# A change to a kernel

A Trainium2 kernel in raw Bass. Each change is traced through the code before it is run; then its result is given, and at the end why.

## The inputs

From the reference program:

~~~python
kernel_name = 'mk_decoder_postln_d4_seqx_r4_945b3a'
~~~

The reference program's inputs, by name, type and shape:

~~~text
x: float32 [16, 128, 256]
ctx_1024: float32 [16, 128, 256]
L0_attn_qkv_w: float32 [256, 768]
L0_attn_qkv_b: float32 [768]
L0_attn_out_w: float32 [256, 256]
L0_attn_out_b: float32 [256]
L0_attn_proj: float32 [16, 16, 64]
L0_xattn_Wq: float32 [256, 256]
L0_xattn_Wk: float32 [256, 256]
L0_xattn_Wv: float32 [256, 256]
L0_ffn_ln1_w: float32 [256]
L0_ffn_ln1_b: float32 [256]
L0_ffn_in_proj_w: float32 [768, 256]
L0_ffn_in_proj_b: float32 [768]
L0_ffn_out_proj_w: float32 [256, 256]
L0_ffn_out_proj_b: float32 [256]
L0_ffn_ln2_w: float32 [256]
L0_ffn_ln2_b: float32 [256]
L0_ffn_router_w: float32 [8, 256]
L0_ffn_w1: float32 [8, 256, 512]
L0_ffn_w2: float32 [8, 512, 256]
L1_attn_norm_w: float32 [256]
L1_attn_Wq: float32 [256, 256]
L1_attn_Wk: float32 [256, 128]
L1_attn_Wv: float32 [256, 128]
L1_attn_Wo: float32 [256, 256]
L1_attn_gate: float32 []
L1_attn_log_temperature: float32 []
L1_xattn_w: float32 [1, 1, 256]
L1_xattn_u: float32 [1, 1, 256]
L1_ffn_wr: float32 [256]
L1_ffn_br: float32 []
L1_ffn_W1: float32 [8, 256, 1024]
L1_ffn_b1: float32 [8, 1024]
L1_ffn_W2: float32 [8, 1024, 256]
L1_ffn_b2: float32 [8, 256]
L2_attn_qkv_w: float32 [256, 768]
L2_attn_c1: float32 []
L2_attn_c2: float32 []
L2_attn_conv1_w: float32 [4, 1, 3]
L2_attn_gn_g: float32 [4]
L2_attn_gn_b: float32 [4]
L2_attn_conv2_w: float32 [1, 4, 3]
L2_attn_conv2_b: float32 [1]
L2_attn_ch_w1: float32 [256, 64]
L2_attn_ch_b1: float32 [64]
L2_attn_ch_w2: float32 [64, 256]
L2_attn_ch_b2: float32 [256]
L2_attn_proj_w: float32 [256, 256]
L2_attn_proj_b: float32 [256]
L2_xattn_Wq: float32 [256, 256]
L2_xattn_bq: float32 [256]
L2_xattn_Wk: float32 [256, 256]
L2_xattn_bk: float32 [256]
L2_xattn_Wv: float32 [256, 256]
L2_xattn_bv: float32 [256]
L2_xattn_Wo: float32 [256, 256]
L2_xattn_bo: float32 [256]
L2_ffn_router_w: float32 [8, 256]
L2_ffn_router_bias: float32 [8]
L2_ffn_sw1: float32 [256, 512]
L2_ffn_sw3: float32 [256, 512]
L2_ffn_sw2: float32 [512, 256]
L2_ffn_ew1: float32 [8, 256, 256]
L2_ffn_ew2: float32 [8, 256, 256]
L3_attn_in_proj_w: float32 [1024, 256]
L3_attn_conv_w: float32 [512, 1, 4]
L3_attn_conv_b: float32 [512]
L3_attn_x_proj_w: float32 [544, 512]
L3_attn_dt_proj_w: float32 [512, 512]
L3_attn_dt_proj_b: float32 [512]
L3_attn_A_log: float32 [512, 16]
L3_attn_D: float32 [512]
L3_attn_out_proj_w: float32 [256, 512]
L3_ffn_k0: bool [512, 1024]
L3_ffn_k1: bool [1024, 1024]
L3_ffn_k2: bool [1024, 256]
L3_ffn_s0: float32 []
L3_ffn_s1: float32 []
L3_ffn_s2: float32 []
~~~

## The kernel

This version passes the check below. Parts that the changes do not touch are left out, as marked.

~~~python
from contextlib import ExitStack
import concourse.bass as bass
from concourse import mybir
F32 = mybir.dt.float32
BF16 = mybir.dt.bfloat16
F32R = mybir.dt.float32r
I32 = mybir.dt.int32
U8 = mybir.dt.uint8
ALU = mybir.AluOpType
ACT = mybir.ActivationFunctionType
AX_X = mybir.AxisListType.X
P = 128
# ... lines 13 to 23 left out
SEQUENCES = 16
GROUPS = 4
ROWS = SEQUENCES * P
TILE_ROWS = {"l0_ffn_experts": 128, "l1_ffn": 128, "l2_ffn": 256}
def tile_count(name, top_k):
    return ROWS * top_k // TILE_ROWS[name] + EXPERTS - 1
TILE_COUNTS = {"l0_ffn_experts": tile_count("l0_ffn_experts", 2), "l1_ffn": tile_count("l1_ffn", 1),
               "l2_ffn": tile_count("l2_ffn", 2)}
MOST_TILES = max(TILE_COUNTS.values())
SPARE_ROWS = max(TILE_COUNTS[name] * TILE_ROWS[name] for name in TILE_COUNTS)
# ... lines 34 to 45 left out
class Net:
    def __init__(self, nc, cx, mid, params, cols, consts):
        self.nc, self.cx, self.params, self.cols = nc, cx, params, cols
        def sb(name, shape, dt=F32):
            return cx.enter_context(nc.sbuf_tensor(name, shape, dt))
# ... lines 51 to 68 left out
        self.before = sb("earlier_expert", [P, EXPERTS * EXPERTS])
# ... lines 70 to 78 left out
        self.banks = [self.psum[:, i, :] for i in range(8)]
# ... lines 80 to 82 left out
    def keep_running(self, pe, bank, n):
        for _ in range(n):
            pe.matmul(bank, self.identb[:], self.mates_q[:].rearrange("p a k -> p (a k)"), start=True, stop=True)
# ... lines 86 to 112 left out
def transposes(pe, net, src, banks, done, src_ready=None, before=0):
# ... lines 114 to 135 left out
    def __init__(self, net, signals, banks=(0, 1)):
        self.net, self.banks = net, banks
        self.var_ready, self.rstd_ready, self.x_ready, self.xT_in_psum = signals
    def run_dve(self, dve, chain, add, g=0):
        net, nc = self.net, self.net.nc
# ... lines 141 to 156 left out
        net, nc = self.net, self.net.nc
# ... lines 158 to 165 left out
        net = self.net
# ... lines 167 to 170 left out
def load_table(net, func, bias=0.0):
# ... lines 172 to 194 left out
        self.net, self.rstd_ready = net, rstd_ready
# ... lines 196 to 212 left out
def slots_act(net, to, src, func, u, own, bias=None):
# ... lines 214 to 225 left out
        self.net = net
# ... lines 227 to 232 left out
        net.stage = stage
# ... lines 234 to 241 left out
        net = self.net
# ... lines 243 to 256 left out
        net = self.net
# ... lines 258 to 283 left out
class Heads16:
# ... lines 285 to 287 left out
    def __init__(self, net, sub, signals, masked, scale, first, pieces, by_act, steps=STEPS, fill={}, ahead=None):
        self.STEPS, self.ahead = steps, ahead
        self.fill = fill
        self.net, self.masked, self.scale, self.first, self.pieces = net, masked, scale, first, pieces
# ... lines 292 to 327 left out
    def take_slots(self, to, src, func, u, own, bias=None):
# ... lines 329 to 358 left out
    def run_pe(self, pe, work):
        net, done = self.net, 0
# ... lines 361 to 377 left out
        for k in range(self.STEPS):
# ... lines 379 to 402 left out
            if ("max", k) in self.fill:
                self.wait_taken(pe, done - 1)
                net.keep_running(pe, net.banks[7], self.fill["max", k])
# ... lines 406 to 453 left out
        net, nc = self.net, self.net.nc
# ... lines 455 to 527 left out
        self.net = net
# ... lines 529 to 622 left out
        self.net, self.banks, self.by_act = net, banks, by_act
# ... lines 624 to 643 left out
def l0_attn(net, prefetch):
# ... lines 645 to 662 left out
    with ExitStack() as sub:
# ... lines 664 to 682 left out
        with nc.Block() as block:
# ... lines 684 to 693 left out
            def _(pe):
# ... lines 695 to 725 left out
                def fill(name, n):
                    side.wait_room(pe, name)
                    net.keep_running(pe, side.bank(name), n)
# ... lines 729 to 997 left out
def l0_ffn_attention(net, prefetch):
    nc = net.nc
    w = net.weights("l0_ffn_attention")
    wq, wk, wv, wo = (tiles(w[n], FT) for n in ("wq", "wk", "wv", "wo"))
    with ExitStack() as sub:
        sig = net.signals(26)
        h_root, h_ready, xb_ready, x1_ready, base_ready, rstd_ready, x_ready, dve_steps = sig[14:22]
        shifted_ready, weighed = sig[22:24]
        router = tiles(net.weights("l0_ffn_experts")["router"], FT)
        net.weights("l0_ffn_attention")
        route = net.routing
        route.begin(sig[24:26])
        table_ready = net.signals(27)[26]
        def pieces(k):
            g, b = divmod(k, NB)
            turned = [("h", g + 2, i) for i in range(2)] if b == 3 and g + 2 < GROUPS else []
            return output_beside(k) + project_beside(k) + turned + route_beside(k)
        first = [("h", 0, 0), ("h", 0, 1)] + FIRST_PIECES + [("h", 1, 0), ("h", 1, 1)]
        heads = Heads16(net, sub, sig[:14], True, DH ** -0.5, first, pieces,
                        lambda name: name[0] in "kq" or name[0] in "hcx" and name[2] == 0, ROUTED_STEPS)
        sb = net.scratch(sub)
        mx, total = sb("logit_max", [P, SEQUENCES]), sb("exp_sum", [P, SEQUENCES])
        prob, chosen, ranks = (sb(n, [P, NB, EXPERTS]) for n in ("prob", "chosen", "ranks"))
        greater, equal = (sb(n, [P, NB, EXPERTS, EXPERTS], BF16) for n in ("greater", "equal"))
        key_rows = net.ctx_room[0][:].rearrange("p b d -> p (b d)")[:, 0:T]
        before, after = Norms(net, sb, "h", h_root), Norms(net, sb, "x", rstd_ready)
        cT = tiles(net.r[:].rearrange("p b d -> p (b d)"), FT)
        normed = net.normed_all
        last = NB * (GROUPS - 1)
        with nc.Block() as block:
            @block.sync
            def _(sp):
                prefetch(sp)
                sp.wait_ge(table_ready, 1)
                load_first_tiles(sp, net, "l0_ffn_experts")
            @block.tensor
            def _(pe):
                pe.wait_ge(net.ready["l0_ffn_attention"], 16)
                def turn(out, src, g, f):
                    for b in range(NB):
                        mm = pe.transpose(out[:, seq(b)], src[:, b, f * P:(f + 1) * P], net.ident[:])
                    return mm
                def work(out, kind, g, i, parts):
                    xT = net.xT_all[:, g, :, :]
                    if kind in "hx":
                        pe.wait_ge(h_ready if kind == "h" else x_ready, NB * (g + 1))
                        return turn(out, normed[:, NB * g:NB * (g + 1), :], g, i)
                    if kind == "c":
                        pe.wait_ge(heads.context_ready, NB * (g + 1))
                        return turn(out, heads.context, g, i)
                    if kind == "k":
                        if i == 0:
                            heads.wait_taken(pe, heads.number["h", g, 1])
                        return project(pe, out, wk, xT, i, of=parts)
                    if kind == "q":
                        return project(pe, out, wq, xT, i, of=parts)
                    if kind == "logits":
                        if g == 0:
                            pe.wait_ge(net.ready["l0_ffn_experts"], 16)
                        heads.wait_taken(pe, heads.number["x", g, 1])
                        return logits_pe(pe, out, xT, router)
                    if kind == "keys":
                        heads.wait_taken(pe, heads.number["logits", g, 0])
                        return turn_logits_pe(pe, net, out, key_rows)
                    if kind == "count":
                        return route.count_pe(pe, out, of_group(g))
                    if kind == "y" and i == 0:
                        heads.wait_taken(pe, heads.number["c", g, 1])
                    for b in (2 * i + part for part in parts):
                        to = out[:, (b % 2) * D:(b % 2 + 1) * D]
# ... lines 1068 to 1073 stand in the diff
                act.wait_ge(net.ready["l0_ffn_attention"], 16)
                def take(src, kind, g, i):
                    if kind == "k":
                        return heads.take_slots(heads.kT[g % 2], src, ACT.Identity, i, w["own"], w["bk"])
                    if kind == "q":
                        return heads.take_slots(heads.qT[g % 2], src, ACT.Identity, i, w["own"], w["bq"])
                    if kind == "c":
                        return nc.scalar.copy(cT[:, 0, :], src)
                    ln = "ln1" if kind == "h" else "ln2"
                    return nc.scalar.activation(net.xT_all[:, g, 0, :], src, ACT.Identity,
                                                scale=w[ln + "_w"][:, 0:1], bias=w[ln + "_b"][:, 0:1])
                def rest(k):
                    for g in routed_in(k - 1, "shift"):
                        act.wait_ge(shifted_ready, g + 1)
                        nc.scalar.activation(prob[:], prob[:], ACT.Exp).then_inc(weighed, 1)
                heads.run_act(act, take, rest)
            @block.vector
            def _(dve):
                chain = Chain(dve, dve_steps)
                def take(src, kind, g, i):
                    if kind == "v":
                        bias = w["bv"].rearrange("p (h d) -> p h d", h=NH).unsqueeze(1)
                        return nc.vector.tensor_tensor(heads.v_heads(g, i),
                                                       src.rearrange("p (b h d) -> p b h d", b=2, h=NH),
                                                       bias.broadcast_to([P, 2, NH, DH]), ALU.add)
                    if kind == "y":
                        x1 = normed[:, NB * g + 2 * i:NB * g + 2 * i + 2, :]
                        dve.wait_ge(xb_ready, g + 1)
                        return nc.vector.tensor_tensor(x1, x1, src.rearrange("p (b d) -> p b d", b=2), ALU.add)
                    if kind == "c":
                        return nc.vector.tensor_copy(cT[:, 1, :], src)
                    if kind == "logits":
                        return nc.vector.tensor_copy(key_rows[0:EXPERTS, :], src[0:EXPERTS, :])
                    if kind == "keys":
                        return nc.vector.tensor_copy(prob[:].rearrange("p b e -> p (b e)"), src[:, 0:NB * EXPERTS])
                    if kind == "count":
                        return route.take_dve(src, of_group(g))
                    ln = "ln1" if kind == "h" else "ln2"
                    return nc.vector.tensor_scalar(net.xT_all[:, g, 1, :], src, w[ln + "_w"][:, 1:2],
                                                   w[ln + "_b"][:, 1:2], ALU.mult, ALU.add)
                def shift(g):
                    heads.wait_taken(dve, heads.number["keys", g, 0])
                    chain(nc.vector.reduce_max(mx[:, of_group(g)], prob[:], AX_X))
                    nc.vector.tensor_tensor(prob[:], prob[:], mx[:, of_group(g)].unsqueeze(2).broadcast_to(
                        [P, NB, EXPERTS]), ALU.subtract).then_inc(shifted_ready, 1)
                def choose(g):
                    of, tt = of_group(g), nc.vector.tensor_tensor
                    dve.wait_ge(weighed, g + 1)
                    chain(nc.vector.reduce_sum(total[:, of], prob[:], AX_X))
                    chain(nc.vector.reciprocal(total[:, of], total[:, of]))
                    chain(tt(prob[:], prob[:], total[:, of].unsqueeze(2).broadcast_to([P, NB, EXPERTS]), ALU.mult))
                    ranks_dve(net, chain, prob[:], greater[:], equal[:])
                def mark(g):
                    of, tt = of_group(g), nc.vector.tensor_tensor
                    mark_dve(net, chain, chosen[:], greater[:], equal[:], ranks[:])
                    chain(tt(route.gates[:, of, :], prob[:], chosen[:], ALU.mult))
                    chain(nc.vector.tensor_copy(route.mask[:, of, :], chosen[:]))
                    route.sofar_dve(chain, of)
                def place(g):
                    heads.wait_taken(dve, heads.number["count", g, 0])
                    route.slots_dve(chain, of_group(g))
                    if g == GROUPS - 1:
                        route.table_dve(chain)
                        nc.vector.engine_nop().then_inc(table_ready, 1)
                def first_norm(g):
                    dve.wait_ge(net.x_back[0][g], 16 * NB)
                    for n in range(NB * g, NB * (g + 1)):
                        before.take(chain, n, net.x_all[:, n, :])
                    before.root(chain, g)
                def rest(k):
# ... lines 1144 to 1231 left out
class Routing:
    def __init__(self, net, sb, name, top_k):
        self.net, self.top_k, self.cols = net, top_k, EXPERT_COLS[name]
        self.tiles, self.tile = TILE_COUNTS[name], TILE_ROWS[name]
# ... lines 1236 to 1240 left out
        self.slot = [sb(f"slot{k}", [P, SEQUENCES]) for k in range(top_k)]
        self.slot_no = [sb(f"slot_number{k}", [P, SEQUENCES], I32) for k in range(top_k)]
        self.weight = [sb(f"slot_gate{k}", [P, SEQUENCES]) for k in range(top_k)]
# ... lines 1244 to 1251 left out
        self.scattered = net.scattered
        self.rows_moved = net.rows_moved
        net.rows_moved += top_k
    def begin(self, signals):
        self.mask_ready, self.slots_ready = signals
# ... lines 1257 to 1274 left out
        out, before = from_tile(self.sofar[:, r - 1, :], 0)
        pe.matmul(out, ones, before, start=True, stop=False)
# ... lines 1277 to 1289 left out
    def slots_dve(self, chain, of):
# ... lines 1291 to 1294 left out
        if self.top_k == 1:
            chain(nc.vector.reduce_sum(self.slot[0][:, of], rank, AX_X))
            nc.vector.tensor_copy(self.slot_no[0][:, of], self.slot[0][:, of]).then_inc(self.slots_ready, 1)
# ... lines 1298 to 1303 left out
        nc.vector.tensor_copy(self.slot_no[0][:, of], low).then_inc(self.slots_ready, 1)
# ... lines 1305 to 1314 left out
        net, nc = self.net, self.net.nc
        tt, ts = nc.vector.tensor_tensor, nc.vector.tensor_scalar
        need, upto, part = self.need[:], self.upto[:], self.part[:]
        chain(ts(upto, self.counts[:], 1.0 / self.tile, (self.tile - 1.0) / self.tile, ALU.mult, ALU.add))
        floor_dve(nc, chain, need, upto, self.whole[:], part)
        chain(nc.vector.tensor_copy(upto, need))
        for k in (1, 2, 4):
            chain(nc.vector.tensor_copy(part, upto))
            chain(tt(upto[:, k:], part[:, k:], part[:, 0:EXPERTS - k], ALU.add))
        shape = [P, self.tiles, EXPERTS]
        number = net.tile_no[:, 0:self.tiles]
        chain(tt(self.past[0], number.unsqueeze(2).broadcast_to(shape), upto.unsqueeze(1).broadcast_to(shape),
                 ALU.is_ge))
        chain(nc.vector.reduce_sum(self.expert[:], self.past[0], AX_X))
        chain(tt(self.past[1], self.past[0], need.unsqueeze(1).broadcast_to(shape), ALU.mult))
        chain(nc.vector.reduce_sum(self.first[:], self.past[1], AX_X))
        chain(tt(self.first[:], number, self.first[:], ALU.subtract))
        chain(ts(self.first[:], self.first[:], float(self.tile), None, ALU.mult))
        chain(ts(self.row[:], self.expert[:], float(ROWS), None, ALU.mult))
        chain(tt(self.row[:], self.row[:], self.first[:], ALU.add))
        chain(nc.vector.tensor_copy(self.table[:, 0, :], self.row[:]))
        chain(ts(self.expert[:], self.expert[:], EXPERTS - 1.0, float(self.cols), ALU.min, ALU.mult))
        chain(nc.vector.tensor_copy(self.table[:, 1, :], self.expert[:]))
    def scatter_pool(self, pool, source, of, blocks=None):
        net, nc = self.net, self.net.nc
        if self.round(of) == 1:
            pool.wait_ge(net.slots_zeroed, 16 * (EXPERTS + 1))
        pool.wait_ge(self.slots_ready, self.round(of))
        for n in blocks or range(of.start, of.stop):
            for k in range(self.top_k):
                nc.gpsimd.indirect_dma_start(
                    net.slots_dram, bass.IndirectOffsetOnAxis(ap=self.slot_no[k][:, n:n + 1], axis=0),
                    source[:, n, :], None).then_inc(self.scattered, 16)
ROWS_AHEAD_OF_BLOCK = 2
FIRST_READY = {"l0_ffn_experts": 16, "l1_ffn": 48}
BEHIND_ROWS = {"l0_ffn_experts": 16, "l1_ffn": 32}
def first_weights(net, name):
    room = net.xT_all[:].rearrange("p g f t -> p (g f t)")
    if name == "l0_ffn_experts":
        return [(room[:, 2048 * t:2048 * (t + 1)], None) for t in range(2)]
    if name == "l1_ffn":
        return [(room[:, 0:4096], net.ctx_room[0][:].rearrange("p b d -> p (b d)")[:, 0:8 + D])]
    return []
def first_rows(net, name):
    if name in FIRST_READY:
        return [net.ctx_room[0][:, 2 + t:3 + t, :] for t in range(ROWS_AHEAD_OF_BLOCK)]
    return []
def load_first_tiles(sp, net, name):
    route, params, cols = net.routing, net.params[name + "_experts"], EXPERT_COLS[name]
    rooms = first_weights(net, name)
    def place_of(t):
        return sp.value_load(route.table[0:1, 1, t:t + 1], min_val=0, max_val=(EXPERTS - 1) * cols)
    both, biases = rooms[0]
    n = both.shape[1]
    at = place_of(0)
    if biases is None:
        sp.dma_start(both, params[:, bass.ds(at, n)]).then_inc(net.first_weights, 16)
    else:
        sp.dma_start(both[:, 0:n // 2], params[:, bass.ds(at, n // 2)]).then_inc(net.first_weights, 16)
        sp.dma_start(biases, params[:, n:][:, bass.ds(at, cols - n)]).then_inc(net.first_weights, 16)
    at_row = [sp.value_load(route.table[0:1, 0, t:t + 1], min_val=0,
                            max_val=EXPERTS * ROWS + (route.tiles - 1) * route.tile)
              for t in range(ROWS_AHEAD_OF_BLOCK)]
    sp.wait_ge(net.scattered, 16 * SEQUENCES * (route.rows_moved + route.top_k))
    for t, room in enumerate(first_rows(net, name)):
        sp.dma_start(room, net.slots_dram[bass.ds(at_row[t], route.tile), :].rearrange(
            "(j p) d -> p j d", p=P)).then_inc(net.rows_ahead[t], 16)
    if biases is None:
        at = place_of(1)
        sp.dma_start(rooms[1][0], params[:, bass.ds(at, n)]).then_inc(net.behind_rows, 16)
    else:
# ... lines 1386 to 1396 stand in the diff
            self.rows_ahead_ready = BEHIND_ROWS[name]
        self.blocks, self.per_bank = self.tile // P, min(512 // self.tile, n_hidden)
        (self.xT_in_psum, self.xT_ready, self.hidden_in_psum, self.hidden_ready, self.out_in_psum,
         self.out_ready) = signals[4:10]
        self.y_rooms = 2 if self.blocks > 1 else 4
        at = 10 + self.y_rooms
        self.stored, self.x_loaded = signals[10:at], signals[at:at + self.x_rooms]
        self.w_loaded = signals[at + self.x_rooms:at + self.x_rooms + rooms]
        assert len(self.w_loaded) == rooms
        self.scattered, self.gathered = net.scattered, net.gathered
        self.rows_moved = routing.rows_moved
        self.cols = EXPERT_COLS[name]
        self.slot_no, self.weight, self.table = routing.slot_no, routing.weight, routing.table
        sb = net.scratch(sub)
        self.xt = [sb(f"tile_x{i}", [P, self.blocks, D]) for i in range(self.x_rooms)]
        room = sb("tile_weights", [P, rooms * self.cols])
        self.w = [room[:, i * self.cols:(i + 1) * self.cols] for i in range(rooms)]
        self.xT = [sb(f"tile_xT{i}", [P, FT, self.tile]) for i in range(2)]
        self.hidden = [sb(f"hidden{i}", [P, n_hidden, self.tile]) for i in range(2)]
        self.y = [net.r[:, i:i + 1, :] if self.blocks == 1 else sb(f"tile_y{i}", [P, self.blocks, D])
                  for i in range(self.y_rooms)]
    def weights_of(self, t):
        if t < len(self.first):
            return self.first[t]
        room, both = self.w[self.room_of(t)], 2 * self.n * D
        return room[:, 0:both], room[:, both:]
    def room_of(self, t):
        return (t - len(self.first)) % self.rooms
    def x_room(self, t):
        return (t - len(self.rows_ahead)) % self.x_rooms
    def x_of(self, t):
        return self.rows_ahead[t] if t < len(self.rows_ahead) else self.xt[self.x_room(t)][:]
    def w1(self, t):
        return tiles(self.weights_of(t)[0][:, 0:self.n * D], FT)
    def w2(self, t):
        return tiles(self.weights_of(t)[0][:, self.n * D:2 * self.n * D], self.n)
    def b1(self, t, m):
        return self.weights_of(t)[1][:, m:m + 1]
    def b2(self, t):
        return self.weights_of(t)[1][:, self.n:self.n + D]
    def tile_rows(self, row):
        return self.net.slots_dram[bass.ds(row, self.tile), :].rearrange("(j p) d -> p j d", p=P)
    def run_sp(self, sp, at_tile={}):
        net = self.net
        row = {}
        def load_x(t):
            if t >= len(self.rows_ahead) + self.x_rooms:
                sp.wait_ge(self.xT_in_psum, t - self.x_rooms + 1)
            row[t] = sp.value_load(self.table[0:1, 0, t:t + 1], min_val=0,
                                   max_val=EXPERTS * ROWS + (self.tiles - 1) * self.tile)
            if t >= len(self.rows_ahead):
                sp.dma_start(self.x_of(t), self.tile_rows(row[t])).then_inc(self.x_loaded[self.x_room(t)], 16)
        def load_w(t):
            if t < len(self.first):
                return
            if t >= len(self.first) + self.rooms:
                sp.wait_ge(self.out_in_psum, t - self.rooms + 1)
                if self.bias:
                    sp.wait_ge(self.out_ready, t - self.rooms + 1)
            at = sp.value_load(self.table[0:1, 1, t:t + 1], min_val=0, max_val=(EXPERTS - 1) * self.cols)
            sp.dma_start(self.w[self.room_of(t)],
                         net.params[self.name + "_experts"][:, bass.ds(at, self.cols)]).then_inc(
                             self.w_loaded[self.room_of(t)], 16)
        early = min(self.rooms, self.x_rooms)
        load_w(0)
        sp.wait_ge(self.scattered, 16 * SEQUENCES * (self.rows_moved + self.top_k))
        load_x(0)
        for t in range(1, early):
            load_x(t)
            load_w(t)
        for t in range(self.tiles):
            if t + early < self.tiles:
                load_x(t + early)
                load_w(t + early)
            sp.wait_ge(self.out_ready, t + 1)
            sp.dma_start(self.tile_rows(row[t]), self.y[t % self.y_rooms] if self.blocks == 1 else self.y[t % self.y_rooms][:]).then_inc(
                self.stored[t % self.y_rooms], 16)
            if t in at_tile:
                at_tile[t](sp)
    def wait_stored(self, engine):
        for i in range(self.y_rooms):
            engine.wait_ge(self.stored[i], 16 * ((self.tiles - 1 - i) // self.y_rooms + 1))
    def run_pe(self, pe):
        net, units = self.net, self.n // self.per_bank
        per_xT = 1 if self.scale is None else 2
        def turn(t):
            if t < len(self.rows_ahead):
                pe.wait_ge(net.rows_ahead[t], self.rows_ahead_ready)
            else:
                pe.wait_ge(self.x_loaded[self.x_room(t)], 16 * ((t - len(self.rows_ahead)) // self.x_rooms + 1))
            if t >= 2:
                pe.wait_ge(self.xT_ready, per_xT * (t - 1))
            for f in range(FT):
                for j in range(self.blocks):
                    at = f * self.tile + j * P
                    mm = pe.transpose(net.banks[self.XT[t % 2]][:, at:at + P],
# ... lines 1493 to 1498 stand in the diff
                    pe.wait_ge(net.behind_rows, self.behind_rows)
                else:
                    pe.wait_ge(net.first_weights, self.first_ready)
            else:
                pe.wait_ge(self.w_loaded[self.room_of(t)], 16 * ((t - len(self.first)) // self.rooms + 1))
            for m in range(self.n):
                unit, i = t * units + m // self.per_bank, m % self.per_bank
                if i == 0 and unit >= len(self.HIDDEN):
                    pe.wait_ge(self.hidden_ready, unit - len(self.HIDDEN) + 1)
                mm = project(pe, net.banks[self.HIDDEN[unit % len(self.HIDDEN)]][:, i * self.tile:(i + 1) * self.tile],
                             self.w1(t), self.xT[t % 2], m)
                if i == self.per_bank - 1:
                    mm.then_inc(self.hidden_in_psum, 1)
        def out(t):
            pe.wait_ge(self.hidden_ready, units * (t + 1))
            if t >= 2:
                pe.wait_ge(self.out_ready, t - 1)
            if t == 0 and len(self.first) == 1:
                pe.wait_ge(net.behind_rows, self.behind_rows)
            for j in range(self.blocks):
# ... lines 1519 to 1524 stand in the diff
        for t in range(self.tiles):
            if t + 1 < self.tiles:
                hidden(t + 1)
            if t + 2 < self.tiles:
                turn(t + 2)
            out(t)
    def run_act(self, act):
        net, units, per = self.net, self.n // self.per_bank, self.per_bank
        for t in range(self.tiles):
            for u in range(units):
                unit = t * units + u
                act.wait_ge(self.hidden_in_psum, unit + 1)
                bank = net.banks[self.HIDDEN[unit % len(self.HIDDEN)]]
                if self.bias:
                    for i, m in enumerate(range(per * u, per * (u + 1))):
                        ins = net.nc.scalar.activation(self.hidden[t % 2][:, m, :],
                                                       bank[:, i * self.tile:(i + 1) * self.tile], self.func,
                                                       bias=self.b1(t, m))
                else:
                    ins = net.nc.scalar.activation(
                        self.hidden[t % 2][:, per * u:per * (u + 1), :].rearrange("p m n -> p (m n)"),
                        bank[:, 0:per * self.tile], self.func)
                ins.then_inc(self.hidden_ready, 1)
    def run_dve(self, dve):
        net, nc = self.net, self.net.nc
        def take_xT(t):
            dve.wait_ge(self.xT_in_psum, t + 1)
            bank = net.banks[self.XT[t % 2]]
            if self.scale is None:
                nc.vector.tensor_copy(self.xT[t % 2][:].rearrange("p f n -> p (f n)"),
                                      bank[:, 0:FT * self.tile]).then_inc(self.xT_ready, 1)
            else:
                for f in range(FT):
                    nc.vector.tensor_scalar(self.xT[t % 2][:, f, :], bank[:, f * self.tile:(f + 1) * self.tile],
                                            self.scale[0][:, f:f + 1], self.scale[1][:, f:f + 1], ALU.mult,
                                            ALU.add).then_inc(self.xT_ready, 1)
        take_xT(0)
        take_xT(1)
        for t in range(self.tiles):
            if t + 2 < self.tiles:
                take_xT(t + 2)
            dve.wait_ge(self.out_in_psum, t + 1)
            y = self.y[t % self.y_rooms]
            y = y if self.blocks == 1 else y[:]
            if t >= self.y_rooms:
                dve.wait_ge(self.stored[t % self.y_rooms], 16 * (t // self.y_rooms))
            bank = net.banks[self.OUT[t % 2]][:, 0:self.blocks * D].rearrange("p (j d) -> p j d", j=self.blocks)
            if self.bias:
                ins = nc.vector.tensor_tensor(y, bank,
                                              self.b2(t).unsqueeze(1).broadcast_to([P, self.blocks, D]), ALU.add)
            else:
                ins = nc.vector.tensor_copy(y, bank)
            ins.then_inc(self.out_ready, 1)
class Arrival:
    def __init__(self, net, slot_no, weight, rows):
        self.net, self.slot_no, self.weight, self.rows = net, slot_no, weight, rows
        net.first_landed += 16 * len(slot_no)
        self.first_landed = net.first_landed
        for g in range(1, GROUPS):
            net.rows_landed[g] += 16 * NB * len(slot_no)
        self.landed = list(net.rows_landed)
    def run_pool(self, hold):
        net, nc = self.net, self.net.nc
        for n in range(SEQUENCES):
            if n % NB == 0:
                hold(n // NB)
            for k, slot_no in enumerate(self.slot_no):
                nc.gpsimd.indirect_dma_start(
                    self.rows(k, n), None, net.slots_dram,
                    bass.IndirectOffsetOnAxis(ap=slot_no[:, n:n + 1], axis=0)).then_inc(
                        net.gathered[n // NB] if n >= NB else net.first_rows[n], 16)
    def wait_dve(self, dve, n):
        if n < NB:
            dve.wait_ge(self.net.first_rows[n], self.first_landed)
# ... lines 1599 to 1610 left out
        self.net = net
# ... lines 1612 to 1643 left out
def l0_ffn_experts(net, prefetch):
    nc = net.nc
    w = net.weights("l0_ffn_experts")
    with ExitStack() as sub:
# ... lines 1648 to 1650 left out
        homes, route = Homes(net), net.routing
        BROUGHT = net.banks[experts.OUT[0]]
# ... lines 1653 to 1675 left out
    net.homes = homes
# ... lines 1677 to 1683 left out
        self.net, self.rstd_ready = net, rstd_ready
# ... lines 1685 to 1726 left out
def l1_attn(net, prefetch):
# ... lines 1728 to 1730 left out
    with ExitStack() as sub:
# ... lines 1732 to 1752 left out
        arrival = Arrival(net, net.homes.slot_no, net.homes.weight, lambda k, n: rows[k][:, n, :])
        choice = net.weights("l1_ffn")
        net.weights("l1_attn")
        route = net.routing
# ... lines 1757 to 1759 left out
        ROUNDS, COUNT = [of_group(g) for g in range(GROUPS)], 7
# ... lines 1761 to 1766 left out
        with nc.Block() as block:
            @block.sync
            def _(sp):
# ... lines 1770 to 1776 left out
                load_first_tiles(sp, net, "l1_ffn")
            @block.tensor
            def _(pe):
# ... lines 1780 to 1811 left out
                        pe.matmul(net.banks[SCORES[u][j]][:], net.identb[:],
                                  mask[:].rearrange("p a k -> p (a k)"), start=True, stop=True)
                    for a in range(4):
                        b, i = 2 * u + a // 2, a % 2
                        if shift:
                            for j in range(2):
                                r = 4 * b + 2 * i + j
                                pe.matmul(net.banks[SCORES[u][j]][:, seq(a)],
                                          net.ident[0:16, r:r + 1].broadcast_to([16, P]), negT[0:16, :],
                                          start=False, stop=True, skip_group_check=True)
                    for a in range(4):
                        b, i = 2 * u + a // 2, a % 2
                        for j in range(2):
                            rows = slice(HD * j, HD * (j + 1))
                            lt, rt = (i if x == "q" else 2 for x in (lhs_tile, rhs_tile))
                            mm = pe.matmul(net.banks[SCORES[u][j]][:, seq(a)], qkT[rows, lt, seq(b)],
                                           qkT[rows, rt, seq(b)], start=False, stop=True,
                                           skip_group_check=True, tile_position=(HD * j, 0))
                            if a == 3:
                                mm.then_inc(done, 1)
                def scores(g):
                    pe.wait_ge(unitT_ready, 3 * (g + 1))
                    if g:
                        pe.wait_ge(exp_ready, 4 * g)
                    for u in range(2):
                        four(u, "q", "k", net.causal_qk, scores_ready, False)
                def shifted(g):
                    pe.wait_ge(neg_ready, g + 1)
                    pe.transpose(net.banks[NEG_T][0:16, 0:P], mx[:].rearrange("p b i j -> p (b i j)"),
                                 net.ident[:]).then_inc(negT_in_psum, 1)
                    pe.wait_ge(negT_ready, g + 1)
                    for u in range(2):
                        four(u, "k", "q", net.causal_kq, shifted_ready, True)
                def sums(g):
                    following = min(g + 2, GROUPS)
                    pe.wait_ge(ones_ready, 2)
                    pe.wait_ge(unit_ready, NB * following)
                    pe.wait_ge(v_ready, NB * following)
                    if g:
                        pe.wait_ge(r_ready, NB * g)
                    for b in range(NB):
                        if b % 2 == 0:
                            pe.wait_ge(exp_ready, 4 * g + 2 * (b // 2 + 1))
                        for h in range(Q_HEADS):
                            mm = pe.matmul(net.banks[SUMS[b]][:, h * (HD + 1):(h + 1) * (HD + 1)],
                                           probs[:, h // 2, b, h % 2, :], v[g % 2][:, b, h // 2, :],
                                           start=True, stop=True)
                        mm.then_inc(sums_ready, 1)
                def turn_context(g):
                    pe.wait_ge(context_ready, NB * (g + 1))
                    for f in range(FT):
                        for b in range(NB):
                            mm = pe.transpose(net.banks[CT[f]][:, seq(b)], context[:, b, f * P:(f + 1) * P],
                                              net.ident[:])
                        mm.then_inc(cT_in_psum, 1)
                def output(g):
                    pe.wait_ge(cT_ready, 2 * (g + 1))
                    if g:
                        pe.wait_ge(gated, 2 * g)
                    for b in range(NB):
                        project_tokens(pe, half(net, Y, b), contextT, b, wo).then_inc(y_ready, 1)
                def turn_wkv(g):
                    pe.wait_ge(wkv_loaded[g], 16)
                    pe.wait_ge(r_ready, NB * (g + 1))
                    for b in range(NB):
                        for f in range(FT):
                            mm = pe.transpose(half(net, WKV, b)[:, f * P:(f + 1) * P],
                                              net.xT_all[:, g, f, seq(b)], net.ident[:])
                    mm.then_inc(wkv_in_psum, 1)
                def count(i):
# ... lines 1882 to 1889 stand in the diff
                    if g + 1 < GROUPS:
                        turn_x(g + 1)
                    if g:
                        output(g - 1)
                    if g + 1 < GROUPS:
                        qkv(g + 1)
                    shifted(g)
                    sums(g)
                    if g == GROUPS - 1:
# ... lines 1899 to 1904 stand in the diff
                count(1)
                output(GROUPS - 1)
                turn_wkv(GROUPS - 1)
                count(2)
                count(3)
            @block.scalar
            def _(act):
                def take_x(g):
                    for f in range(FT):
                        act.wait_ge(hT_in_psum, 2 * g + f + 1)
                        nc.scalar.activation(net.xT_all[:, g, f, :], net.banks[HT[f]][:], ACT.Copy,
                                             scale=w["norm_w"][:, f:f + 1]).then_inc(hT_ready, 1)
                def take_qkv(g):
                    of = turns.round_of_new(g)
                    turns.wait(act, of)
                    for b in range(NB):
                        act.wait_ge(qkv_in_psum, NB * g + b + 1)
                        if g:
                            act.wait_ge(reduced, NB * (g - 1) + b + 1)
                        nc.scalar.activation(squares[:, b, :, :].rearrange("p h d -> p (h d)"),
                                             net.banks[QKV[b]][:, 0:6 * HD], ACT.Square,
                                             scale=turns.scale(of, turns.RMS, b)).then_inc(squares_ready, 1)
                        if g >= 2 and b == 0:
                            act.wait_ge(sums_ready, NB * (g - 1))
                        nc.scalar.activation(v[g % 2][:, b, :, 0:HD],
                                             net.banks[QKV[b]][:, 6 * HD:].rearrange("p (h d) -> p h d", h=2),
                                             ACT.Copy, scale=turns.scale(of, turns.RMS, b)).then_inc(v_ready, 1)
                def take_unit(g):
                    for k in range(3):
                        act.wait_ge(unitT_in_psum, 3 * g + k + 1)
                        nc.scalar.copy(qkT[:, k, :], net.banks[UNIT_T[k]][:]).then_inc(unitT_ready, 1)
                def exponential(g):
                    if g:
                        act.wait_ge(sums_ready, NB * g)
                    for u in range(2):
                        for j in range(2):
                            act.wait_ge(shifted_ready, 4 * g + 2 * u + j + 1)
                            nc.scalar.activation(
                                probs[:, j, 2 * u:2 * u + 2, :, :].rearrange("p b i q -> p (b i q)"),
                                net.banks[SCORES[u][j]][:], ACT.Exp, scale=temp[:, 0:1]).then_inc(exp_ready, 1)
                def take_context(g):
                    if g:
                        act.wait_ge(y_ready, NB * g)
                    for f in range(FT):
                        act.wait_ge(cT_in_psum, 2 * g + f + 1)
                        nc.scalar.activation(contextT[:, f, :], net.banks[CT[f]][:], ACT.Copy,
                                             scale=w["gate"][:, 0:1]).then_inc(cT_ready, 1)
                def normalise(g, i, kind, done, blocks=range(NB)):
                    turns.wait(act, i)
                    for b in blocks:
                        nc.scalar.activation(x_of(g)[:, b, :], x_of(g)[:, b, :], ACT.Identity,
                                             scale=turns.scale(i, kind, b),
                                             bias=turns.bias(i, kind, b)).then_inc(done, 1)
                def sigmoid(g):
                    act.wait_ge(x1_ready, NB * (g + 1))
                    if g:
                        act.wait_ge(added, g)
                    nc.scalar.activation(gate[:], x_of(g), ACT.Sigmoid).then_inc(gate_ready, 1)
                def arrive(g):
                    normalise(g, turns.round_of_new(g), turns.NEW, arrived)
                act.wait_ge(net.ready["l1_attn"], 16)
                nc.scalar.activation(temp[:], w["log_temperature"], ACT.Exp).then_inc(temp_ready, 1)
                arrive(0)
                take_x(0)
                take_qkv(0)
                arrive(1)
                take_unit(0)
                act.wait_ge(temp_ready, 1)
                for g in range(GROUPS):
                    if g + 1 < GROUPS:
# ... lines 1975 to 1994 left out
            def _(dve):
                chain = Chain(dve, dve_steps)
                tt, ts, stt = nc.vector.tensor_tensor, nc.vector.tensor_scalar, nc.vector.scalar_tensor_tensor
                def arrive(g):
                    dve.wait_ge(net.x_back[1][g], 16)
                    for b in range(NB):
                        x = x_of(g)[:, b, :]
                        arrival.sum_dve(dve, chain, x, x, NB * g + b, lambda x: turns.take(
# ... lines 2003 to 2089 left out
                def place(i):
                    dve.wait_ge(counted, i + 1)
                    route.take_dve(net.banks[COUNT], ROUNDS[i]).then_inc(counts_taken, 1)
# ... lines 2093 to 2100 left out
                for g in range(GROUPS):
# ... lines 2102 to 2112 left out
                    if g == GROUPS - 1:
                        dve.wait_ge(net.ready["l1_ffn"], 16)
# ... lines 2115 to 2137 left out
            def _(pool):
# ... lines 2139 to 2143 left out
                arrival.run_pool(hold)
# ... lines 2145 to 2148 left out
def l1_ffn(net, prefetch):
    nc = net.nc
    with ExitStack() as sub:
        experts = Sparse(net, sub, "l1_ffn", net.signals(24), net.routing, 8, ACT.Relu, rooms=4, bias=True)
# ... lines 2153 to 2169 left out
def l2_attn(net, prefetch):
# ... lines 2171 to 2175 left out
    with ExitStack() as sub:
# ... lines 2177 to 2203 left out
        arrival = Arrival(net, net.routing.slot_no, [], lambda k, n: rows[:, n, :])
# ... lines 2205 to 2209 left out
        with nc.Block() as block:
# ... lines 2211 to 2374 left out
            def _(dve):
                chain = Chain(dve, dve_steps)
                tt, ts, stt = nc.vector.tensor_tensor, nc.vector.tensor_scalar, nc.vector.scalar_tensor_tensor
                def arrive(g):
                    of = slice(NB * g, NB * (g + 1))
                    for n in range(NB * g, NB * (g + 1)):
                        arrival.wait_dve(dve, n)
# ... lines 2382 to 2486 left out
            def _(pool):
                nc.gpsimd.memset(rows_in[:], 0.0)
                nc.gpsimd.memset(act_in[:], 0.0).then_inc(zeros_ready, 1)
                arrival.run_pool(lambda g: None)
# ... lines 2491 to 2614 left out
def l2_ffn(net, prefetch):
# ... lines 2616 to 2618 left out
    with ExitStack() as sub:
# ... lines 2620 to 2623 left out
        route = Routing(net, sb, "l2_ffn", 2)
# ... lines 2625 to 2641 left out
        with nc.Block() as block:
# ... lines 2643 to 2649 left out
            def _(pe):
# ... lines 2651 to 2658 left out
                def gate_and_up(u):
                    g, m = divmod(u, 4)
                    if u == 4:
                        pe.wait_ge(sigmoid_ready, 1)
                        pe.wait_ge(route.slots_ready, 1)
# ... lines 2664 to 2769 left out
def side_work(u):
# ... lines 2771 to 2785 left out
    if g == 0:
        return {12: ("new", 2, 0), 13: ("new", 2, 1), 29: ("new", 3, 0), 31: ("new", 3, 1)}.get(n)
# ... lines 2788 to 2797 left out
        self.net, (self.in_psum, self.steps) = net, signals
# ... lines 2799 to 2814 left out
        net = self.net
# ... lines 2816 to 2819 left out
        net = self.net
# ... lines 2821 to 2832 left out
def l3_decoder(net, prefetch):
# ... lines 2834 to 2861 left out
    with ExitStack() as sub:
# ... lines 2863 to 2888 left out
        net.turn_next = False
# ... lines 2890 to 2892 left out
        def small_room(name, shape):
# ... lines 2894 to 2896 left out
            at = small.get("used", ffn_at)
# ... lines 2898 to 2931 left out
        arrival = Arrival(net, *kept_for_arrival(net), rows_of)
# ... lines 2933 to 2948 left out
        with nc.Block() as block:
            @block.tensor
            def _(pe):
# ... lines 2952 to 3149 left out
                net.keep_running(pe, net.banks[SUMS[0]], 15)
# ... lines 3151 to 3406 left out
            def _(dve):
# ... lines 3408 to 3445 left out
                def arrive(g):
                    for b in range(NB):
                        n = NB * g + b
                        arrival.sum_dve(dve, chain, net.r[:, b, :], base[:, n, :], n, lambda r: chain.step(
# ... lines 3450 to 3549 left out
            def _(pool):
# ... lines 3551 to 3590 left out
                arrival.run_pool(hold)
# ... lines 3592 to 3676 left out
EXPERT_COLS = {"l0_ffn_experts": 2048, "l1_ffn": 4096 + 8 + D, "l2_ffn": 1024}
BODIES = {"l0_attn": l0_attn, "l0_xattn": l0_xattn, "l0_ffn_attention": l0_ffn_attention,
          "l0_ffn_experts": l0_ffn_experts,
          "l1_attn": l1_attn, "l1_ffn": l1_ffn,
# ... lines 3681 to 3691 left out
SUBLAYERS = ["l0_attn", "l0_xattn", "l0_ffn_attention", "l0_ffn_experts", "l1_attn", "l1_ffn",
             "l2_attn", "l2_xattn", "l2_ffn", "l3_attn", "l3_xattn", "l3_ffn"]
PLACES = {"l0_attn": (0, 0), "l0_xattn": (1, 0), "l0_ffn_attention": (0, 0), "l0_ffn_experts": (1, 0),
          "l1_attn": (0, 0), "l1_ffn": (0, 4096), "l2_attn": (1, 0), "l2_xattn": (0, 0), "l2_ffn": (1, 0),
          "l3_attn": (0, 0), "l3_ffn": (0, 2176)}
WHOLE = ("l0_attn", "l0_xattn", "l0_ffn_attention", "l0_ffn_experts", "l1_attn", "l1_ffn", "l2_attn", "l2_xattn", "l2_ffn",
# ... lines 3698 to 3700 left out
def decoder(nc, x, ctx, out, params, cols, consts):
    with ExitStack() as cx:
        mid = ExitStack()
        net = Net(nc, cx, mid, params, cols, consts)
# ... lines 3705 to 3712 left out
        net.ready = {s: cx.enter_context(nc.semaphore(f"{s}_weights_ready")) for s in SUBLAYERS}
        net.ctx_ready = [cx.enter_context(nc.semaphore(f"ctx{i}_ready")) for i in range(2)]
        net.scattered = cx.enter_context(nc.semaphore("rows_scattered"))
        net.gathered = [cx.enter_context(nc.semaphore(f"rows_gathered{g}")) for g in range(GROUPS)]
        net.rows_moved = 0
        net.rows_landed = [0] * GROUPS
        net.first_rows = [cx.enter_context(nc.semaphore(f"first_rows{b}")) for b in range(NB)]
        net.first_landed = 0
        net.first_weights = cx.enter_context(nc.semaphore("first_tiles_weights"))
        net.behind_rows = cx.enter_context(nc.semaphore("weights_behind_first_rows"))
        net.rows_ahead = [cx.enter_context(nc.semaphore(f"rows_ahead{t}")) for t in range(ROWS_AHEAD_OF_BLOCK)]
        net.slots_zeroed = cx.enter_context(nc.semaphore("slots_zeroed"))
        x_stored = [cx.enter_context(nc.semaphore(f"x_stored{i}")) for i in range(2)]
        net.wkv_stored = cx.enter_context(nc.semaphore("wkv_stored"))
        net.x_back = [[cx.enter_context(nc.semaphore(f"x_back{i}_group{g}")) for g in range(GROUPS)]
                      for i in range(2)]
        out_stored = cx.enter_context(nc.semaphore("out_stored"))
        between = [nc.dram_tensor(f"stream{i}", x.shape, F32).ap() for i in range(2)]
        net.wkv = nc.dram_tensor("context_quotients", [GROUPS, P, FT * T], F32).ap()
        net.c_rows = nc.dram_tensor("state_outputs", [GROUPS, STATES, T], F32).ap()
        net.slots_dram = nc.dram_tensor("expert_slots", [EXPERTS * ROWS + SPARE_ROWS, D], F32).ap()
        ctx_g = ctx.rearrange("(g b) t d -> g t b d", b=NB)
        x_g = x.rearrange("(g b) t d -> g t b d", b=NB)
        def load_weights(sp, sub):
            n = sum(c for _, c in cols.get(sub, []))
# ... lines 3738 to 3767 left out
        net.zero_slots, net.load_ctx = zero_slots, load_ctx
        net.store_group, net.store_across, net.store_out = store_group, store_across, store_out
        net.load_groups, net.load_weights = load_groups, load_weights
# ... lines 3771 to 3855 left out
        def routing(scope, name, top_k):
            net.routing = Routing(net, lambda n, shape, dt=F32: scope.enter_context(
                nc.sbuf_tensor(f"{name}_route_{n}", shape, dt)), name, top_k)
        with ExitStack() as early:
# ... lines 3860 to 3872 left out
            with ExitStack() as second:
                routing(second, "l1_ffn", 1)
# ... lines 3875 to 3921 left out
def parameters(i):
# ... lines 3923 to 3956 left out
    out["l1_ffn"] = [
# ... lines 3958 to 4025 left out
        "before": np.tile(np.tril(np.ones((EXPERTS, EXPERTS), np.float32), -1).reshape(1, -1), (P, 1)),
# ... lines 4027 to 4036 left out
~~~

## The check

Each version is built for the chip and then run in the instruction-level simulator with its race detector on. The run must end, and the outputs must be finite and agree with the reference within bounds. A version can fail by a data race, a semaphore race, a deadlock, NaN or inf, wrong values, a read of memory that it has not written, or a refusal by the build. The simulator fills memory that was never written with NaN and refuses most reads of bytes that still belong to an earlier tile.

## Change 1, to the kernel above

~~~diff
--- before.py
+++ after.py
@@ -1068,6 +1068,8 @@
                         mm = project_tokens(pe, to, cT, b, wo) if kind == "y" else project_tokens(pe, to, xT, b, wv)
                     return mm
                 heads.run_pe(pe, work)
+                pe.wait_ge(route.slots_ready, GROUPS)
+                net.keep_running(pe, net.banks[0], 44)
             @block.scalar
             def _(act):
                 load_table(net, ACT.Exp)
@@ -1386,11 +1388,12 @@
         sp.dma_start(both[:, n // 2:], params[:, n // 2:][:, bass.ds(at, n // 2)]).then_inc(net.behind_rows, 16)
 class Sparse:
     XT, HIDDEN, OUT = (0, 1), (2, 3, 4, 7), (5, 6)
+    BURSTS = {"l1_ffn": (12, 8)}
     def __init__(self, net, sub, name, signals, routing, n_hidden, func, rooms, scale=None, bias=False):
         top_k = routing.top_k
         self.net, self.name, self.top_k, self.n, self.func = net, name, top_k, n_hidden, func
         self.rooms, self.x_rooms, self.scale, self.bias = rooms, min(rooms, 4) if TILE_ROWS[name] > P else rooms, scale, bias
-        self.tiles, self.tile = TILE_COUNTS[name], TILE_ROWS[name]
+        self.tiles, self.tile, self.bursts = TILE_COUNTS[name], TILE_ROWS[name], self.BURSTS.get(name, (0, 0))
         self.first, self.rows_ahead = first_weights(net, name), first_rows(net, name)
         if self.first:
             self.first_ready, self.behind_rows = FIRST_READY[name], BEHIND_ROWS[name]
@@ -1493,6 +1496,8 @@
                                       self.x_of(t)[:, j, f * P:(f + 1) * P], net.ident[:])
             mm.then_inc(self.xT_in_psum, 1)
         def hidden(t):
+            if t == 0:
+                net.keep_running(pe, net.banks[self.OUT[0]], self.bursts[1])
             pe.wait_ge(self.xT_ready, per_xT * (t + 1))
             if t < len(self.first):
                 if t:
@@ -1519,6 +1524,7 @@
                 mm = project_tokens(pe, net.banks[self.OUT[t % 2]][:, j * D:(j + 1) * D], self.hidden[t % 2], j,
                                     self.w2(t))
             mm.then_inc(self.out_in_psum, 1)
+        net.keep_running(pe, net.banks[self.OUT[0]], self.bursts[0])
         turn(0)
         turn(1)
         hidden(0)
@@ -1882,8 +1888,11 @@
                     if i:
                         pe.wait_ge(counts_taken, i)
                     route.count_pe(pe, net.banks[COUNT], ROUNDS[i]).then_inc(counted, 1)
+                pe.wait_ge(net.first_rows[2], arrival.first_landed)
+                net.keep_running(pe, net.banks[COUNT], 16)
                 turn_x(0)
                 qkv(0)
+                net.keep_running(pe, net.banks[COUNT], 20)
                 turn_unit(0)
                 for g in range(GROUPS):
                     scores(g)
@@ -1899,6 +1908,7 @@
                         count(0)
                     if g + 1 < GROUPS:
                         turn_unit(g + 1)
+                        net.keep_running(pe, net.banks[COUNT], 10)
                     turn_context(g)
                     if g:
                         turn_wkv(g - 1)
~~~

### Trace

1. The hunks in order.
- l0_ffn_attention, PE tail: a wait on `route.slots_ready` for `GROUPS` (4), then 44 dummy matmuls into bank 0.
- `Sparse`: `BURSTS` and `self.bursts`, which is (12, 8) for l1_ffn and (0, 0) otherwise.
- `hidden(0)`: 8 dummies into bank `OUT[0]` = 5.
- `run_pe`: 12 dummies into bank 5 before `turn(0)`.
- l1_attn start: a wait on `net.first_rows[2]`, 16 dummies into `COUNT` = bank 7, and 20 more after `qkv(0)`.
- l1_attn loop: 10 dummies into bank 7 after `turn_unit(g + 1)`, for g = 0, 1, 2.

2. Operands. `keep_running` issues `pe.matmul(bank, self.identb[:], self.mates_q[:]...)` with `start=True, stop=True`. Its destination is one whole bank, `self.psum[:, i, :]`. Who writes `mates_q`? The loading lines are left out, but `keep_running` is already called in l0_attn's PE code and again in l3_decoder, so both operands are live before and after every new call. No SBUF is added.

3. l0 tail: can the wait hang? `slots_dve` ends each round in `.then_inc(self.slots_ready, 1)`, and `place(g)` runs it for each group: 1, 2, 3, 4. `scatter_pool` waits for the same round number. `place(3)` needs `heads.number["count", 3, 0]` to be taken, and PE issued that count inside `heads.run_pe`, before the new wait. Nothing on DVE then needs a later PE instruction. The wait is met.

4. Could bank 0 still have a reader? `place(3)` follows the taking of count 3, which follows keys, logits, and the `heads.wait_taken(pe, heads.number["x", g, 1])` of group 3. The x pieces follow c and y, so attention for group 3 is finished. The last exponential on ACT reads `prob`, which is SBUF. After slot 4, DVE works only on SBUF, `table_dve` first. Bank 0 has no pending reader on this chain.

5. `Sparse`. For l0_ffn_experts the range is 0, so `BROUGHT` on bank 5 is untouched. For l1_ffn, PE issues 12 dummies, turn(0) into bank 0, turn(1) into bank 1, 8 dummies, then hidden(0) into banks 2 and 3. Does DVE touch bank 5 meanwhile? `take_xT(0)` and `take_xT(1)` read banks 0 and 1; the first read of `OUT[0]` follows `out_in_psum` >= 1, incremented by out(0). The Trainium skill's PSUM page says matmuls complete in program order, so out(0) lands after the dummies. For tile 2, `out_ready` still guards bank 5.

6. l1_attn start. `first_landed` includes both of `homes.slot_no`, and pool increments `first_rows[2]` by 16 for each k at n = 2. The target is the total of all its increments to that point, the value that `wait_dve` also awaits. No partial count can meet it. The gather depends on earlier stores and `hold(0)`, whose body is left out; DVE needs that row before `turn_x(0)` anyway. Nothing closes a cycle through PE.

7. Is bank 7 holding QKV data after `qkv(0)`? The bank tuples are left out. `scores(g)` stays live across `qkv(g+1)` until `neg_ready`, so four SCORES and four QKV banks must be disjoint and fill all eight. `sums(g)` waits `v_ready` for `NB * following`, a group beyond its own v, which fits SUMS lying on the QKV banks. `count(0)` comes directly after `sums(3)` and waits for `counts_taken` only if i > 0, which fits bank 7 on the SCORES side. One line between them is unseen. On that reading the 20 dummies precede any score and hit no QKV data.

8. The loop bursts, g = 0, 1, 2. Could ACT still read bank 7 as a score bank? `sums(g)` at b = 2 waits `exp_ready` 4g + 4: 4, 8, 12. All four exponentials are then complete. Could bank 7 be a UNIT_T bank, just written? UNIT_T needs three; the tuple is unseen, so this stays the open point. `scores(g+1)` starts its banks afresh with `start=True`, so the burst leaves no stale sum.

9. `count(0)` runs only at g = 3, where the burst is skipped, so no count is overwritten.

10. The riskiest access is the 10-matmul burst into bank 7 beside `turn_unit`. The `exp_ready` wait in `sums` closes it against score readers; the unseen UNIT_T and QKV assignments leave some doubt. No printed line yields a fault, so the forecast is a pass.

Verdict before the run: it passes the check (chance of passing: 80 in 100).

### Result

The version passed the check. It also gave the right result on a Trainium2 chip.

## Why change 1 passed

A near version failed with a semaphore race:

~~~text
SemaphoreRace: PE (I-5808) waits for semaphore $196 rows_scattered >= 432, which can be met by Pool (I-6873) (incremented it to 16), Pool (I-6876) (incremented it to 32), Pool (I-6879) (incremented it to 48), Pool (I-6882) (incremented it to 64), Pool (I-6885) (incremented it to 80), Pool (I-6888) (incremented it to 96), Pool (I-6891) (incremented it to 112), Pool (I-6894) (incremented it to 128), Pool (I-6909) (incremented it to 144), Pool (I-6912) (incremented it to 160), Pool (I-6918) (incremented it to 176), Pool (I-6921) (incremented it to 192), Pool (I-6924) (incremented it to 208), Pool (I-6927) (incremented it to 224), Pool (I-6930) (incremented it to 240), Pool (I-6933) (incremented [cut]
~~~

From that version to this one:

~~~diff
--- before.py
+++ after.py
@@ -1069,6 +1069,6 @@
                     return mm
                 heads.run_pe(pe, work)
-                pe.wait_ge(net.scattered, 16 * SEQUENCES * route.top_k - 16 * 5)
-                net.keep_running(pe, net.banks[0], 16)
+                pe.wait_ge(route.slots_ready, GROUPS)
+                net.keep_running(pe, net.banks[0], 44)
             @block.scalar
             def _(act):
~~~

The place most easily broken is the new tail after `heads.run_pe(pe, work)`, where PE must pick a moment to start its dummy matmuls.

The near version waited on `net.scattered` for `16 * SEQUENCES * route.top_k - 16 * 5`, which is 512 - 80 = 432. `scatter_pool` issues 32 indirect DMAs here, each with `.then_inc(self.scattered, 16)`, so 432 stands for 27 of 32, and the code does not fix which 27. The message says so: PE's wait for `rows_scattered >= 432` "can be met by" a list of Pool increments. The Trainium skill's DMA page states that the writes of DMAs are not ordered among themselves and that an intermediate value does not tell which bytes landed. The passing wait in `load_first_tiles` asks for the full 512.

This version waits on `pe.wait_ge(route.slots_ready, GROUPS)`. Its increments come from DVE, one per group, on `nc.vector.tensor_copy(self.slot_no[0][:, of], low)`, four in all. The wait asks for all four, so no different subset can meet it. The rule comes from the message; the DMA page supports it. The other new wait, `arrival.first_landed` on `net.first_rows[2]`, likewise asks for the whole total, 16 for each `slot_no`.

The trace in hindsight. The forecast was right. Step 3 decided it: four DVE increments, a wait for four, and no later PE instruction needed. It argued only against a hang; that the wait takes the full count of its semaphore was stated outright only in step 6, for `first_rows[2]`. One remark in step 7 is false: no line between `sums(g)` and `count(0)` is unseen. Only the printed `if g == GROUPS - 1:` (line 1898) stands between them, and the diff's hunk begins at line 1899 with `count(0)`. The slip does not change that step's reading of bank 7.

Steps 4, 7 and 8 rested on left-out lines: the bank tuples of l1_attn and the inside of `Heads16`. The pass settles in the simulator the doubt over `UNIT_T` and `QKV` against bank 7, and the bank 0 question. The chip gave the right result too.

To carry over. When a change adds a wait on a semaphore that many DMAs in flight increment, check that it asks for the full total, or that each increment it does not count is ordered after the wait or after the counted ones; otherwise a partial count can be met by different sets of DMAs, while a full count of single-engine increments cannot.
